# A change to a kernel

A Trainium2 kernel in Tile. Each change is traced through the code before it is run; then its result is given, and at the end why.

## The reference

~~~python
import numpy as np
import jax
import jax.numpy as jnp
def _softmax(x, axis=-1):
    return jax.nn.softmax(x, axis=axis)
def _gelu(x):
    return jax.nn.gelu(x, approximate=True)
def _silu(x):
    return jax.nn.silu(x)
def _sigmoid(x):
    return jax.nn.sigmoid(x)
def _layernorm(x, axis=-1, eps=1e-5):
    m = jnp.mean(x, axis=axis, keepdims=True)
    v = jnp.var(x, axis=axis, keepdims=True)
    return (x - m) / jnp.sqrt(v + eps)
def _scatter_add(tgt, idx, src, axis=0):
    return tgt.at[idx].add(src)
def _segment_sum(src, seg, n):
    return jax.ops.segment_sum(src, seg, n)
kernel_name = 'mk_adj_preln_d1_adj_256_c98efe'
def setup_inputs(seed: int = 0):
    np.random.seed(seed)
    _w = jnp.asarray
    def _rec_inputs():
        import jax
        import jax.numpy as jnp
        _gk = jax.random.key(seed)
        x = 7.22e-05 + 1 * jax.random.normal(jax.random.fold_in(_gk, 1), (32, 512, 256), jnp.float32)
        _w = (1.0 + jnp.arange(512, dtype=jnp.float32)) ** -0.5
        _w = _w / _w.mean()
        _pij = jnp.clip(0.0625 * _w[:, None] * _w[None, :], 0.0, 1.0)
        _a = jax.random.uniform(jax.random.fold_in(_gk, 2), (32, 512, 512)) < _pij
        _a = jnp.logical_or(_a, jnp.swapaxes(_a, -1, -2))
        _a = jnp.logical_or(_a, jnp.eye(512, dtype=bool))
        _af = _a.astype(jnp.float32)
        adj = _af
        return x, adj
    x, adj = _rec_inputs()
    def _L0_gnn_setup():
        import jax, jax.numpy as jnp
        import numpy as np
        from jax import lax
        DIM = 256
        EPS = 1e-05
        def _bn(h, g, b, m, v):
            scale = g / jnp.sqrt(v + EPS)
            return h * scale[None, :, None] + (b - m * scale)[None, :, None]
        def _conv1d(h, w, pad):
            return lax.conv_general_dilated(h, w, window_strides=(1,), padding=[(pad, pad)], dimension_numbers=('NCH', 'OIH', 'NCH'))
        key = jax.random.key(seed)
        ks = jax.random.split(key, 16)
        bs, n, d = (16, 2048, DIM)
        s = 0.05
        return {'x': jax.random.normal(ks[0], (bs, n, d), jnp.float32), 'mask': jnp.ones((bs, n, n), jnp.float32), 'w_se': jax.random.normal(ks[1], (3, d), jnp.float32) * s, 'b_se': jnp.zeros((3,), jnp.float32), 'conv1_w': jax.random.normal(ks[2], (d, d, 1), jnp.float32) * s, 'bn1_g': jnp.ones((d,), jnp.float32), 'bn1_b': jnp.zeros((d,), jnp.float32), 'bn1_m': jnp.zeros((d,), jnp.float32), 'bn1_v': jnp.ones((d,), jnp.float32), 'conv2_w': jax.random.normal(ks[3], (d, d, 17), jnp.float32) * s, 'bn2_g': jnp.ones((d,), jnp.float32), 'bn2_b': jnp.zeros((d,), jnp.float32), 'bn2_m': jnp.zeros((d,), jnp.float32), 'bn2_v': jnp.ones((d,), jnp.float32), 'w_msg': jax.random.normal(ks[4], (d, d), jnp.float32) * s, 'b_msg': jnp.zeros((d,), jnp.float32), 'w_ih': jax.random.normal(ks[5], (3 * d, 2 * d), jnp.float32) * s, 'b_ih': jnp.zeros((3 * d,), jnp.float32), 'w_hh': jax.random.normal(ks[6], (3 * d, d), jnp.float32) * s, 'b_hh': jnp.zeros((3 * d,), jnp.float32)}
    _L0_gnn_all = _L0_gnn_setup()
    _L0_gnn_in = {k: v for k, v in _L0_gnn_all.items() if k in ('w_se', 'b_se', 'conv1_w', 'bn1_g', 'bn1_b', 'bn1_m', 'bn1_v', 'conv2_w', 'bn2_g', 'bn2_b', 'bn2_m', 'bn2_v', 'w_msg', 'b_msg', 'w_ih', 'b_ih', 'w_hh', 'b_hh', )}
    del _L0_gnn_all
    return {
        "x": x,
        "adj": adj,
        "L0_gnn_w_se": _L0_gnn_in["w_se"],
        "L0_gnn_b_se": _L0_gnn_in["b_se"],
        "L0_gnn_conv1_w": _L0_gnn_in["conv1_w"],
        "L0_gnn_bn1_g": _L0_gnn_in["bn1_g"],
        "L0_gnn_bn1_b": _L0_gnn_in["bn1_b"],
        "L0_gnn_bn1_m": _L0_gnn_in["bn1_m"],
        "L0_gnn_bn1_v": _L0_gnn_in["bn1_v"],
        "L0_gnn_conv2_w": _L0_gnn_in["conv2_w"],
        "L0_gnn_bn2_g": _L0_gnn_in["bn2_g"],
        "L0_gnn_bn2_b": _L0_gnn_in["bn2_b"],
        "L0_gnn_bn2_m": _L0_gnn_in["bn2_m"],
        "L0_gnn_bn2_v": _L0_gnn_in["bn2_v"],
        "L0_gnn_w_msg": _L0_gnn_in["w_msg"],
        "L0_gnn_b_msg": _L0_gnn_in["b_msg"],
        "L0_gnn_w_ih": _L0_gnn_in["w_ih"],
        "L0_gnn_b_ih": _L0_gnn_in["b_ih"],
        "L0_gnn_w_hh": _L0_gnn_in["w_hh"],
        "L0_gnn_b_hh": _L0_gnn_in["b_hh"],
    }
def reference(x, adj, L0_gnn_w_se, L0_gnn_b_se, L0_gnn_conv1_w, L0_gnn_bn1_g, L0_gnn_bn1_b, L0_gnn_bn1_m, L0_gnn_bn1_v, L0_gnn_conv2_w, L0_gnn_bn2_g, L0_gnn_bn2_b, L0_gnn_bn2_m, L0_gnn_bn2_v, L0_gnn_w_msg, L0_gnn_b_msg, L0_gnn_w_ih, L0_gnn_b_ih, L0_gnn_w_hh, L0_gnn_b_hh):
    import jax
    import jax.numpy as jnp
    def _L0_gnn_ref(x, mask, w_se, b_se, conv1_w, bn1_g, bn1_b, bn1_m, bn1_v, conv2_w, bn2_g, bn2_b, bn2_m, bn2_v, w_msg, b_msg, w_ih, b_ih, w_hh, b_hh):
        import jax, jax.numpy as jnp
        import numpy as np
        from jax import lax
        DIM = 256
        EPS = 1e-05
        def _bn(h, g, b, m, v):
            scale = g / jnp.sqrt(v + EPS)
            return h * scale[None, :, None] + (b - m * scale)[None, :, None]
        def _conv1d(h, w, pad):
            return lax.conv_general_dilated(h, w, window_strides=(1,), padding=[(pad, pad)], dimension_numbers=('NCH', 'OIH', 'NCH'))
        d = x.shape[-1]
        xc = jnp.transpose(x, (0, 2, 1))
        h = _bn(_conv1d(xc, conv1_w, 0), bn1_g, bn1_b, bn1_m, bn1_v)
        h = jax.nn.relu(h)
        h = _bn(_conv1d(h, conv2_w, 8), bn2_g, bn2_b, bn2_m, bn2_v)
        x_conv = jnp.transpose(jax.nn.relu(h + xc), (0, 2, 1))
        s = x @ w_se.T + b_se
        sq = jnp.sum(s * s, axis=-1)
        dist = sq[:, :, None] + sq[:, None, :] - 2.0 * jnp.einsum('bnd,bmd->bnm', s, s)
        A = jnp.exp(-dist) * mask
        msg = jax.nn.relu(x @ w_msg.T + b_msg)
        x_nmp = jnp.einsum('bnm,bmd->bnd', A, msg)
        x_in = jnp.concatenate([x_conv, x_nmp], axis=-1)
        gi = x_in @ w_ih.T + b_ih
        gh = x @ w_hh.T + b_hh
        gi_r, gi_z, gi_n = (gi[..., :d], gi[..., d:2 * d], gi[..., 2 * d:])
        gh_r, gh_z, gh_n = (gh[..., :d], gh[..., d:2 * d], gh[..., 2 * d:])
        r = jax.nn.sigmoid(gi_r + gh_r)
        z = jax.nn.sigmoid(gi_z + gh_z)
        nn_ = jnp.tanh(gi_n + r * gh_n)
        return (1.0 - z) * nn_ + z * x
    h = jnp.maximum(_layernorm(x, axis=-1), 0.0)
    x = x + _L0_gnn_ref(h, adj, L0_gnn_w_se, L0_gnn_b_se, L0_gnn_conv1_w, L0_gnn_bn1_g, L0_gnn_bn1_b, L0_gnn_bn1_m, L0_gnn_bn1_v, L0_gnn_conv2_w, L0_gnn_bn2_g, L0_gnn_bn2_b, L0_gnn_bn2_m, L0_gnn_bn2_v, L0_gnn_w_msg, L0_gnn_b_msg, L0_gnn_w_ih, L0_gnn_b_ih, L0_gnn_w_hh, L0_gnn_b_hh)
    return x
~~~

## The kernel

This version passes the check below. Parts that the changes do not touch are left out, as marked.

~~~python
from contextlib import ExitStack
import concourse.bass as bass
import concourse.tile as tile
from concourse import mybir
from concourse.masks import make_identity
from concourse._compat import with_exitstack
F32 = mybir.dt.float32
BF16 = mybir.dt.bfloat16
AF = mybir.ActivationFunctionType
ALU = mybir.AluOpType
PSUM = bass.MemoryType.PSUM
P = 128
# ... lines 13 to 16 left out
    ("bn1_g", 2), ("bn2_g", 2), ("bn1_b", 2), ("bn2_b", 2),
    ("bn1_m", 2), ("bn2_m", 2), ("bn1_v", 2), ("bn2_v", 2),
    ("b_ih", 6), ("b_hh", 6),
]
_COL = {}
_NCOL = 0
for _n, _w in _VECS:
    _COL[_n] = _NCOL
    _NCOL += _w
from itertools import islice
# ... lines 27 to 33 stand in the diff
TURNED = 8
LEAD = 9
LONE = 6
HALF = 256
ORDER = (3, 0, 4, 2, 1)
GSCALE = (0.5, -0.5, -1.0 / 6.0, 1.0 / 6.0, 1.0)
@with_exitstack
def kernel_body(
    ctx: ExitStack,
    tc: tile.TileContext,
    x: bass.AP,
    adj: bass.AP,
    vecs: bass.AP,
    b_se: bass.AP,
    b_msg: bass.AP,
    w_se: bass.AP,
    w_msg: bass.AP,
    conv1_w: bass.AP,
    conv2_w: bass.AP,
    w_ih: bass.AP,
    w_hh: bass.AP,
    out: bass.AP,
):
    nc = tc.nc
    B, N, D = x.shape
    NT = N // P
    ND = D // P
    NH, NZ, RV = ND * UG, 2 * ND * UG, ND * (UG + 1)
    def sizes(g):
        nu = STARTS[g + 1] - STARTS[g]
        return nu, ND * nu, 2 * ND * nu, ND * (nu + 1)
    now = 0.0
    LAG = 0.17
    BUSY = 0.5
    HAND = 0.04
    MADE, BORN = {}, {}
    def region(a):
        step = a.ap[0][0]
        size = 1 + sum((c - 1) * s for s, c in a.ap[1:])
        if a.tensor.name in ON_PSUM:
            return 0, P, 0, N
# ... lines 75 to 81 stand in the diff
                yield k, end
    def released(name):
        return max([BORN.get(name, 0.0), *MADE.get(name, {}).values()])
    def done(*tiles):
        at = 0.0
        for a in tiles:
            for k, end in met(a.tensor.name, region(a)):
                if k[4]:
                    at = max(at, end + HAND)
        return at
    def after(who, outs, ins):
# ... lines 93 to 97 left out
        for a in outs:
            at = max(at, BORN.get(a.tensor.name, 0.0))
# ... lines 100 to 112 left out
    class Pool:
        def __init__(self, pool, bufs, on_dram=False, on_psum=False):
# ... lines 115 to 117 left out
        def tile(self, shape, dtype, **more):
            t = self.pool.tile(shape, dtype, **more)
            self.made.append(t.tensor.name)
            BORN[t.tensor.name] = self.born
            if self.on_psum:
                ON_PSUM.add(t.tensor.name)
            if self.on_dram:
                ON_DRAM.add(t.tensor.name)
            elif "name" in more:
                ring = self.rings.setdefault(more["name"], [])
                n = more.get("bufs", self.bufs)
                if len(ring) >= n:
                    BORN[t.tensor.name] = released(ring[-n]) + HAND
                ring.append(t.tensor.name)
            return t
        def over(self):
            return max(map(released, self.made)) + HAND
        def free(self, name, bufs=None):
            ring, n = self.rings.get(name, []), bufs or self.bufs
            return released(ring[-n]) + HAND if len(ring) >= n else 0.0
    ON_DRAM, ON_PSUM = set(), set()
    def pool_of(where, name, bufs, **more):
        pool = where.enter_context(tc.tile_pool(name=name, bufs=bufs, **more))
        return Pool(pool, bufs, more.get("space") == bass.MemoryType.DRAM, more.get("space") == PSUM)
    const = pool_of(ctx, "const", 1)
    front = pool_of(ctx, "front", 2)
    cv = pool_of(ctx, "cv", 1)
    dram = pool_of(ctx, "dram", 1, space=bass.MemoryType.DRAM)
# ... lines 146 to 151 left out
    def elements(t):
        n = 1
        for k in t.shape[1:]:
# ... lines 155 to 157 left out
    class Engine:
# ... lines 159 to 161 left out
        def dma_start(self, dst, src, **more):
            run = 4 * min(dst.ap[-1][1], src.ap[-1][1])
            name = "P" if self.name == "POOL" else "H"
            lanes = LANES.setdefault(name, [0.0] * 8)
            at = max(self.free, after("DMA", [dst], [src]), lanes[0])
# ... lines 167 to 172 left out
            flow = (self.free + (2.6 if name == "P" else 1.85), 4 * elements(dst) * dst.shape[0] / rate)
            FLOW.append(flow)
# ... lines 175 to 208 left out
        now = max(now, after("PE", [out], ins)) + took
        more = 0.15 if took < 0.1 and elements(out) > P else 0.0
        note("PE", [out], ins, now + 0.163 + more)
    def matmul(ps, lhsT, rhs, **more):
        nonlocal narrow
        few = lhsT.shape[0] < 32
        on_pe(ps, [lhsT, rhs], (0.065 if few else max(0.2235, 0.005 + elements(ps) / 600.0)) + 0.1 * (few != narrow))
        narrow = few
        nc.tensor.matmul(ps, lhsT, rhs, **more)
# ... lines 218 to 226 left out
        nc.tensor.matmul(ps, a, identb, start=True, stop=True)
# ... lines 228 to 252 left out
    def settle_stores():
        while STORES:
            STORES.pop(0)()
    XS, HT, HB, HR, HR_AT, HG, XN, XR = {}, {}, {}, {}, {}, {}, {}, {}
# ... lines 257 to 262 left out
    begun = told = 0
# ... lines 264 to 273 left out
    def load(b, xs=None):
# ... lines 275 to 277 left out
        NORM_AT[b] = done(XS[b])
    def row_free():
        return len(HTS) < 2 or not (HTS[-2] in HR or HTS[-2] is None and turning)
# ... lines 281 to 283 left out
    def load_row(b):
        if b not in HR and row_free():
            HTS.append(b)
            settle_stores()
            HR[b] = front.tile([P, ND, N], F32, name="hT", bufs=2)
            sp.dma_start(HR[b], HD[b])
            HR_AT[b] = done(HR[b])
    def load_graph(b):
        if b < B and b not in HG and begun > b:
            settle_stores()
            HG[b] = front.tile([P, ND, N], F32, name="hTg", bufs=1)
            sp.dma_start(HG[b], HD[b])
    def load_gates(b):
        if b >= B or b in HB:
            return
        settle_stores()
        HB[b] = late.tile([P, ND, N], F32, name="hTb", bufs=2)
        sp.dma_start(HB[b], HD[b])
        HB_AT[b] = done(HB[b])
    def load_conv(b):
        if b < B and b not in XC and evacuated.get(b, 1e9) <= now:
            XC[b] = late.tile([P, ND, N], F32, name="xconv", bufs=2)
            sp.dma_start(XC[b], CD[b])
            XC_AT[b] = done(XC[b])
    def residual(b):
        if b not in XC or b in RES or now < max(XC_AT.get(b, 1e9), HB_AT.get(b, 1e9)):
            return
        dve.tensor_tensor(XC[b], XC[b], HB[b], op=ALU.add)
# ... lines 312 to 316 left out
    def load_sums(b):
        if b < B and b not in XN:
            settle_stores()
# ... lines 320 to 322 left out
            XN_AT[b] = done(XN[b])
    prep_ctx = ExitStack()
    prep = pool_of(prep_ctx, "prep", 1)
# ... lines 326 to 329 left out
    w1 = const.tile([P, ND, D], F32, name="w1")
    sp.dma_start(w1, conv1_w)
    wraw = prep.tile([P, ND, 2, 3, 3, D], F32, name="wraw")
    pool.memset(wraw[:, :, 0, 0, 0, :], 0.0)
    wflat = wraw.rearrange("p i a b c o -> p i (a b c) o")
    wmsg = const.tile([P, ND, D + 3], F32, name="wmsg")
    bmsg = const.tile([P, D + 3], F32, name="bmsg")
# ... lines 337 to 342 left out
    def rsqrt(dst, var):
        n = dst.shape[-1]
        t = front.tile([P, 4], F32, name="veps")
        dve.tensor_scalar(t[:, :n], var, EPS, None, op0=ALU.add)
# ... lines 347 to 351 left out
    def bn_affine(rs):
# ... lines 353 to 355 left out
        dve.tensor_tensor(sc, g, rs, op=ALU.mult)
        t = const.tile([P, 2 * ND], F32, name="bn_t")
        dve.tensor_tensor(t, m, sc, op=ALU.mult)
        dve.tensor_tensor(sh, bb, t, op=ALU.subtract)
# ... lines 360 to 362 left out
        return h1[:, : Q * sizes(g)[3]].rearrange("p (q i v) -> p q i v", q=Q, i=ND)
    def zeros(g):
        at = input_of(g)
        for b in range(B + 1):
            v = U * b - STARTS[g]
            if 0 <= v <= sizes(g)[0]:
                pool.memset(at[:, : Q if v == sizes(g)[0] else LEAD, :, v : v + 1], 0.0)
                if v > 0:
                    pool.memset(at[:, Q - 1 : Q, :, v - 1 : v], 0.0)
    zeros(0)
# ... lines 373 to 385 stand in the diff
                m = self.masks[b, c] = front.tile([P, N], F32, name="m_sb", bufs=4)
                rows = adj[b].rearrange("(k i) m -> i k m", i=32)
                if b < TURNED:
                    sp.dma_start(m, adj[b, c * P : (c + 1) * P, :])
                for g in range(P // 32 if b >= TURNED else 0):
                    at = c * P + 32 * g
                    sp.dma_start(
                        m[32 * g : 32 * g + 32, :].rearrange("i (k j) -> i k j", j=32),
                        rows[:, :, at : at + 32],
# ... lines 395 to 397 left out
    def norm(b):
        xs = XS[b]
        st = front.tile([P, NT, 6], F32, name="st")
        mv = front.tile([P, NT, 2], F32, name="mv")
        rstd = front.tile([P, NT], F32, name="rstd")
        shift = front.tile([P, NT], F32, name="shift")
        step = NT // 2 if b == 0 else NT
        for c in range(NT):
# ... lines 406 to 409 left out
            if c % 2:
                yield done(rstd) + 0.3 if c == NT - 1 and b != 1 else 0.0
        for c0 in range(0, NT, step):
            k = slice(c0, c0 + step)
            dve.scalar_tensor_tensor(
                shift[:, k], mv[:, k, 0], -1.0, rstd[:, k], op0=ALU.mult, op1=ALU.mult
            )
            if b != 1:
                scaled.add(b)
            yield dve.free + 0.2 if b != 1 else 0.0
            for c in range(c0, c0 + step):
                if b == 0 and c % 2:
                    dve.tensor_scalar(
                        xs[:, c, :], xs[:, c, :], rstd[:, c : c + 1], shift[:, c : c + 1],
                        op0=ALU.mult, op1=ALU.add,
# ... lines 425 to 427 left out
                act.activation(
                    xs[:, c, :], xs[:, c, :], AF.Identity if b < TURNED else AF.Relu,
                    bias=shift[:, c : c + 1], scale=rstd[:, c : c + 1],
                )
                if c % 2 and c < NT - 1:
                    yield act.free + LAG if b != 1 else 0.0
    def norm_some(b):
        if now < NORM_AT[b] or b in scaled and act.free > now + BUSY:
            return False
        NORM_AT[b] = next(NORMS[b], NORM_AT[b])
        if NORMS[b].gi_frame is None:
# ... lines 439 to 441 left out
    def norm_t(b, d):
        xn = XS[b]
        if d == 0:
            settle_stores()
            HT[b] = front.tile([P, ND, N], F32, name="hT", bufs=2)
        ps = bank()
        for c in range(NT):
            turn(ps[:, c * P : (c + 1) * P], xn[:, c, d * P : (d + 1) * P])
        act.activation(HT[b][:, d, :], ps, AF.Relu)
        if d == ND - 1:
            XS.pop(b)
            if b < DIRECT:
                HG[b] = HT[b]
            store_at(act.free + 0.4, HD[b], HT[b])
    def conv1(g, b, o):
        hT = HT[b] if g == 0 else HR[b]
        v0, at = U * b - STARTS[g], input_of(g)
# ... lines 459 to 461 left out
        ps = bank()
# ... lines 463 to 467 left out
        parts = [
            (slice(LEAD, Q), first, full - first, Q * first),
            (slice(0, LEAD), max(first, 1), min(last + 1, U) - max(first, 1), Q * max(first, 1) - LEAD),
        ]
        for q, v, k, n in parts:
            src = bass.AP(ps.tensor, ps.offset + n - n0, [ps.ap[0], (1, LEAD), (Q, k)])
            act.activation(
                at[:, q, o, v0 + v : v0 + v + k], src, AF.Relu,
                bias=bn1_sh[:, o : o + 1], scale=bn1_sc[:, o : o + 1],
            )
        if last == U:
            act.activation(
                at[:, LEAD : LEAD + N - Q * full, o, v0 + full], ps[:, Q * full - n0 : n1 - n0],
                AF.Relu, bias=bn1_sh[:, o : o + 1], scale=bn1_sc[:, o : o + 1],
            )
    def fives(src, n, rv, new, again=None):
        flat = src.rearrange("p q e -> p (q e)")
        def get(k, some=n):
            return src[:, k : k + 3 * some - 2 : 3, :]
        def sub(dst, a, b):
            if n == 2 and a > 2:
                dve.tensor_tensor(dst, over(a), get(b) if b < 3 else over(b), op=ALU.subtract)
                return
            some = n if a < 3 else n - 1
            dve.tensor_tensor(dst[:, :some, :], get(a, some), get(b, some), op=ALU.subtract)
            if a > 2:
                at = [src[:, 3 * n - 3 + b, :], flat[:, (b - 3) * rv + 1 : (b - 2) * rv + 1]]
                dve.tensor_tensor(
                    dst[:, some, :], flat[:, (a - 3) * rv + 1 : (a - 2) * rv + 1], at[b > 2],
                    op=ALU.subtract,
                )
        def over(k):
            e = src[:, k, :]
            return bass.AP(e.tensor, e.offset, [e.ap[0], (1 - 3 * rv, 2), (1, rv)])
        def less2(dst, a, b):
            dve.scalar_tensor_tensor(dst, a, -2.0, b, op0=ALU.mult, op1=ALU.add)
        d1 = new()
        sub(d1, 3, 1)
        yield d1
        t = new()
        sub(t, 2, 0)
        yield None
        less2(t, t, d1)
        yield t
        if not again:
            t = new()
        sub(t, 4, 2)
        yield None
        less2(t, d1, t)
        yield t
        f2 = new()
        sub(f2, 3, 2)
        yield None
        t = new()
# ... lines 522 to 525 left out
        less2(f2, get(1), f2)
        yield f2
    def fives_alone(src, n, rv, t):
        flat = src.rearrange("p q e -> p (q e)")
        def each(op, ks):
            for m, some in ((slice(0, n - 1), None), (n - 1, flat)):
                def part(k):
                    if k is None:
                        return t[:, m, :]
                    if some is None or k < 3:
                        return src[:, k : k + 3 * n - 5 : 3, :] if some is None else src[:, 3 * n - 3 + k, :]
                    return flat[:, (k - 3) * rv + 1 : (k - 2) * rv + 1]
                op(t[:, m, :], *[part(k) for k in ks])
        def whole(op, ks):
            op(t, *[t if k is None else src[:, k : k + 3 * n - 2 : 3, :] for k in ks])
        def minus(a, b):
            op = lambda dst, x, y: dve.tensor_tensor(dst, x, y, op=ALU.subtract)
            (each if max(k for k in (a, b) if k is not None) > 2 else whole)(op, (a, b))
        def times(by):
            op = lambda dst, x, y: dve.scalar_tensor_tensor(dst, x, by, y, op0=ALU.mult, op1=ALU.add)
            def run(a, b):
                (each if max(k for k in (a, b) if k is not None) > 2 else whole)(op, (a, b))
# ... lines 548 to 554 left out
        ):
            for k, (op, a, b) in enumerate(steps):
                op(a, b)
                yield t if k == len(steps) - 1 else None
    def phases(name, n, rv, bufs):
        t = cv.tile([P, n * RV], F32, name=name, bufs=bufs)
        return t[:, : n * rv].rearrange("p (q e) -> p q e", e=rv)
    def x1_of(where, rv):
        t = where.tile([P, 6 * RV], F32, name="x1", bufs=1)
        return t[:, : 6 * rv].rearrange("p (q e) -> p q e", e=rv)
    def operands(g):
        rv = sizes(g)[3]
        h = h1[:, : Q * rv].rearrange("p (q e) -> p q e", q=Q)
        if g == 0:
            more = iter([cv, prep] * 2)
            firsts = fives(h, 6, rv, lambda: x1_of(next(more), rv), again=True)
        else:
            firsts = fives_alone(h, 6, rv, x1_of(cv, rv))
        for x1 in firsts:
            yield None
            if x1 is not None:
                yield from fives(x1, 2, rv, lambda: phases("x2", 2, rv, 6))
    def ends(x2, rv):
        xd = phases("xd", 2, rv, 2)
        d0 = x2[:, 0, :]
        d02 = bass.AP(d0.tensor, d0.offset, [d0.ap[0], (1, 2), (1, rv)])
        dve.tensor_tensor(
            xd, d02, x2[:, 1:2, :].to_broadcast([P, 2, rv]), op=ALU.subtract
# ... lines 583 to 602 stand in the diff
    FIRST_FAST = 0
    W_BASE, taken = [], 0
    def new_w():
        nonlocal taken
        taken += 1
        return cv.tile([P, ND, D], F32, name="w", bufs=RING)
    def store_w(dst, src):
        later(act.free + 0.3, lambda: pool.dma_start(dst, src))
    def store_sum(dst, a, b):
        def first():
            end = pool.dma_start(dst, a)
            later(end + 4.0, lambda: pool.dma_start(dst, b, accum_op=ALU.add))
# ... lines 615 to 658 stand in the diff
                WS.append(w)
                W_AT.append(act.free + LAG)
                yield 0.0
    def weights_again():
        for m in range(25, 25 * NG):
            W_BASE.append(taken)
            w = {}
            for k in (1,) if m % 25 == LONE else (2, 0, 1):
                yield
                w[k] = new_w()
                sp.dma_start(w[k], WD[m % 25][:, k])
            WS.append(w)
            W_AT.append(done(*(w.values() if isinstance(w, dict) else [w])))
    again = weights_again()
    def load_weights(done):
        while len(WS) >= 25 and taken < done + RING and next(again, 0) is None:
# ... lines 675 to 679 left out
    def sum_all(to=1e9):
        nonlocal summed_to
        while SUMS and summed_to < to:
            summed_to += 1
            SUMS.pop(0)[1]()
    def summed(g):
        nonlocal read
        y = None
        _, nh, nz, _ = sizes(g)
        def columns(name, **more):
            return cv.tile([P, NZ], F32, name=name, **more)[:, :nz]
        def add(dst, a, b, op=ALU.add):
            SUMS.append((sums_at, lambda: dve.tensor_tensor(dst, a, b, op=op)))
        def onto(f, z, op=ALU.add):
            SUMS.append((
                sums_at, lambda: dve.tensor_tensor(y[:, :, f], y[:, :, f], z, op=op)
            ))
        def more(dst, a, k, b, op=ALU.add):
            SUMS.append((
                sums_at, lambda: dve.scalar_tensor_tensor(dst, a, k, b, op0=ALU.mult, op1=op)
            ))
        def both(dst, ps):
            nonlocal bank_at, sums_at
            if len(ps) == 1:
                act.activation(dst, ps[0], AF.Copy)
            else:
                for k, half in enumerate(ps):
                    n = half.shape[-1]
                    act.activation(dst[:, k * n : (k + 1) * n], half, AF.Copy)
# ... lines 709 to 711 left out
        for j1 in ORDER:
# ... lines 713 to 722 left out
            add(z[:, 0, :], z[:, 0, :], n3)
# ... lines 724 to 732 left out
            add(n2, n1, n2, ALU.subtract)
            more(n1, n1, 2.0, n2, ALU.subtract)
            add(zends, zends, n1[:, None, :].to_broadcast([P, 2, nz]))
            more(z[:, 1, :], n3, 2.0, n2)
            read = summed_to + len(SUMS)
            if j1 == 3:
                def first(z=z):
                    nonlocal y
                    y = cv.tile([P, 9 * NZ], F32, name="y")[:, : 9 * nz].rearrange("p (e f n) -> p e f n", e=3, f=3)
                    for f in range(3):
                        later(dve.free + 0.1, lambda f=f: act.activation(
                            y[:, :, f], z, AF.Copy, scale=float(1 << f)
                        ))
                SUMS.append((None, first))
            elif j1 in (0, 4):
                onto(j1 // 2, z)
            else:
                for f in range(3):
                    onto(f, z, ALU.subtract if (f, j1) == (1, 2) else ALU.add)
        SUMS.append((sums_at, lambda: EVAC.extend(
            (dve.free + 0.3, y, g, b, o) for b in batches(g) for o in range(ND)
# ... lines 754 to 756 left out
    def batches(g):
        return range(STARTS[g] // U, (STARTS[g + 1] - 1) // U + 1)
    def evacuate():
# ... lines 760 to 763 left out
        nu, nh, _, _ = sizes(g)
        v0 = U * b - STARTS[g]
        first, last = max(0, -v0), min(U, nu - v0)
        c = o * nu + v0 + first
        ys = y.rearrange("p e f (h n) -> p (e f) h n", h=2)
        if g == 0 and b < 2:
# ... lines 770 to 772 left out
            for dst, src in (
                (XC[b][:, o, : Q * full].rearrange("p (u h k) -> p k h u", h=2, k=9), ys[:, :, :, c : c + full]),
                (XC[b][:, o, Q * full :], ys[:, : N - Q * full, 0, c + full]),
            ):
                act.activation(
                    dst, src, AF.Identity, bias=bn2_sh[:, o : o + 1], scale=bn2_sc[:, o : o + 1]
# ... lines 779 to 783 left out
        act.activation(
            part.rearrange("p (u h k) -> p k h u", h=2, k=9),
            ys[:, :, :, c : c + last - first],
            AF.Identity, bias=bn2_sh[:, o : o + 1], scale=bn2_sc[:, o : o + 1],
        )
        PARTS.append(1e9)
# ... lines 790 to 805 left out
    def all_operands():
        for g in range(NG):
            yield from operands(g)
    xs = all_operands()
    def operand_some():
# ... lines 811 to 815 left out
        got = next(xs)
        if got is not None:
            X2.append(got)
            X_AT.append(dve.free + LAG)
# ... lines 820 to 823 left out
    def prepare_some():
# ... lines 825 to 827 left out
        prepare_at = next(prepare)
        return True
    def convolution():
        nonlocal at_product, cps, wide, in_product, pair
        def product(ps, *terms, clear=(True, True)):
            for o in range(ND):
                pairs = [
                    (w[k][:, i, o * P : (o + 1) * P], t[:, at + i * (nu + 1) : at + i * (nu + 1) + nu])
                    for k, t, at in terms
                    for i in range(ND)
                ]
                for n, (lhsT, rhs) in enumerate(pairs):
                    matmul(
                        ps[:, o * nu : (o + 1) * nu], lhsT, rhs,
                        start=(n == 0 and clear[o]), stop=(n == len(pairs) - 1),
                        skip_group_check=True,
                    )
        done = None
        def hand():
            nonlocal done, in_product
            in_product = False
            if done is not None:
                got, done = done, None
                sums.send(got)
        for g in range(NG):
            sums = summed(g)
            next(sums)
            nu, nh, nz, rv = sizes(g)
            if g == 1:
                first_ctx.close()
                cps = pool_of(ctx, "cps2", 1, space=PSUM)
                pair = [cps.tile([P, N], F32, name=f"ps_c{k}") for k in range(2)]
                matmul(pair[1][:, :NH], ident, h1[:, :NH], start=True, stop=True)
                wide = True
            for n in range(25):
                at_product = m = 25 * g + n
# ... lines 864 to 869 stand in the diff
                    late_pools()
                yield lambda: len(X2) > m and len(WS) > m
                for k in (m, m + 1):
                    if 25 <= k < len(X2) and k not in XD and k % 25 != LONE:
                        XD[k] = ends(X2[k], sizes(k // 25)[3])
                        X_AT[k] = dve.free + LAG
                yield max(X_AT[m], W_AT[m], bank_at if g > 0 else 0.0)
                if exp_waits:
                    yield lambda: not exp_waits
                    yield bank_at
# ... lines 880 to 890 stand in the diff
                    if n == LONE:
                        for k in range(2):
                            product(ps[k], (1, x2[:, 1 - k, :], k), clear=(True, False))
                    else:
                        product(ps[0], (2, x2[:, 1, :], 0), clear=(True, False))
                        act.activation(ps[1], ps[0], AF.Copy)
                        yield act.free + LAG
                        load_weights(W_BASE[m] + 1)
                        for k in range(2):
                            product(ps[k], (k, XD[m][:, k, :], 0), clear=(False, False))
                        del XD[m]
                WS[m] = X2[m] = None
                done = ps if g > 0 else [ps]
                if g > 0:
                    later(now + 0.3, hand)
                at_product = m + 1
                yield now
                if g > 0:
                    yield lambda: done is None
            hand()
    def late_pools():
# ... lines 912 to 914 left out
        late.born = prep.over()
        whh = late.tile([P, ND, 3 * D], F32, name="whh")
        wih = late.tile([P, 2 * ND, 3 * D], F32, name="wih")
        sp.dma_start(whh, w_hh)
        sp.dma_start(wih, w_ih)
        wsum = late.tile([P, 3, 3, D], F32, name="wsum")
        tsum = [
            [late.tile([P, n, HALF], F32, name=f"t{k}_{j}") for j, n in enumerate((2, 1, 1))]
# ... lines 923 to 925 left out
    def weight_sums():
        for k, w in enumerate((whh, wih[:, :ND], wih[:, ND:])):
            a11, a12 = w[:, 0, :D], w[:, 1, :D]
            a21, a22 = w[:, 0, D : 2 * D], w[:, 1, D : 2 * D]
            s1, s2, s4 = (wsum[:, k, j, :] for j in range(3))
            dve.tensor_tensor(s1, a21, a22, op=ALU.add)
            dve.tensor_tensor(s2, s1, a11, op=ALU.subtract)
            dve.tensor_tensor(s4, a12, s2, op=ALU.subtract)
            dve.tensor_tensor(a21, a11, a21, op=ALU.subtract)
# ... lines 935 to 938 left out
    def data_sums(b):
        for source, steps in enumerate(((0, 1), (2,))):
            step = T_STEP.get((b, source), 0)
# ... lines 942 to 945 left out
            if sums_free[n > 1] != b or (HB_AT, RES, XN_AT)[k].get(b, 1e9) > now:
# ... lines 947 to 949 left out
            if n == 0:
                dve.tensor_tensor(
                    t13, t[:, :, HALF:], t[:, 0, :].rearrange("p (h n) -> p h n", h=2),
                    op=ALU.subtract,
                )
            elif n == 1:
                dve.tensor_tensor(t2[:, 0], t[:, 1, HALF:], t13[:, 0], op=ALU.subtract)
            else:
                dve.tensor_tensor(t4[:, 0], t[:, 1, :HALF], t2[:, 0], op=ALU.subtract)
            T_STEP[b, source] = step + 1
            if k > 0:
                T_AT[b, n, source] = dve.free + 0.3
    def messages(b, msg, c):
        ps = bank()[:, : D + 3]
        matmul_sum(ps, [(HG[b][:, i, c * P : (c + 1) * P], wmsg[:, i, :]) for i in range(ND)])
        dve.tensor_tensor(msg[:, c, : D + 3], ps, bmsg, op=ALU.add)
        if c % 2:
# ... lines 967 to 972 stand in the diff
        parts = front.tile([P, NT, 3, 4], BF16, name="parts", bufs=1)
        dve.scalar_tensor_tensor(sq[:, :, :3], s, -1.0, s, op0=ALU.mult, op1=ALU.mult)
        dve.tensor_reduce(v[:, :, 3:4], sq[:, :, :3], axis=mybir.AxisListType.X, op=ALU.add)
        dve.tensor_copy(parts[:, :, 0, :], v)
        dve.tensor_tensor(sq, v, parts[:, :, 0, :], op=ALU.subtract)
        dve.tensor_copy(parts[:, :, 1, :], sq)
        dve.tensor_tensor(parts[:, :, 2, :], sq, parts[:, :, 1, :], op=ALU.subtract)
        dve.tensor_copy(
            augl[:, :, :27].rearrange("p c (k m i) -> p c k m i", k=3, i=3),
            parts[:, :, None, :, :3].to_broadcast([P, NT, 3, 3, 3]),
        )
        dve.tensor_copy(
            augr[:, :, 0, :27].rearrange("p c (k m i) -> p c k m i", k=3, i=3),
            parts[:, :, :, None, :3].to_broadcast([P, NT, 3, 3, 3]),
        )
        dve.tensor_copy(augr[:, :, 0, 27:30], parts[:, :, :, 3])
        dve.tensor_copy(augr[:, :, 1:, :], augr[:, :, :1, :].to_broadcast([P, NT, 3, 32]))
    def factors_t():
        settle_stores()
        ps = bank()
        turn_parts(ps[:, :P], gr.augl.rearrange("p c k -> p (c k)"))
        act.activation(gr.left, ps[:, :P], AF.Copy)
        ps = bank()
        for c in range(NT):
            turn_parts(ps[:, c * P : (c + 1) * P], gr.augr[:, c].rearrange("p r k -> p (r k)"))
        act.activation(gr.rightb, ps, AF.Copy)
    def kernel_exp(at, msg):
        nonlocal exp_waits
# ... lines 1001 to 1006 left out
        for c in range(NT):
            k = slice(32 * c, 32 * c + 30)
            matmul(
                pss[c], gr.left[k, :], gr.rightb[k, :], start=True, stop=True,
                tile_position=(32 * c, 0),
            )
        for c in range(NT):
            act.activation(at[:, c, :], pss[c], AF.Exp, scale=2.0, bias=msg[:, c, D + 3 :])
    def masked(b, at, c):
        if (b, c) not in gr.masks:
            gr.ask(NT * b + c + 1 - gr.asked)
        if b < TURNED:
            m, ps = gr.masks.pop((b, c)), bank()
            for k in range(NT):
                turn(ps[:, k * P : (k + 1) * P], m[:, k * P : (k + 1) * P])
            part = at[:, :, c * P : (c + 1) * P]
            dve.tensor_tensor(part, ps.rearrange("p (k n) -> p k n", k=NT), part, op=ALU.mult)
            later(now + 1.0, lambda: gr.ask(1))
            return
        dve.transpose(gr.right, gr.masks.pop((b, c)))
        if c > 0:
            gr.ask(1)
        dve.tensor_tensor(at[:, c, :], gr.right, at[:, c, :], op=ALU.mult)
    def gather(b, msg, at, d):
        ps = bank()
        matmul_sum(ps, [(msg[:, c, d * P : (d + 1) * P], at[:, c, :]) for c in range(NT)])
        sums = gr.right if d == 0 else at[:, 0, :]
        act.activation(sums, ps, AF.Copy)
# ... lines 1035 to 1037 left out
    def blocks(t, rows, o):
        for g in range(P // 32):
            at = o * P + 32 * g
            sp.dma_start(
                t[32 * g : 32 * g + 32, :].rearrange("i (k j) -> i k j", j=32),
                rows[:, :, at : at + 32],
# ... lines 1044 to 1048 left out
    def begin(b):
        nonlocal begun, turning
        if b >= TURNED:
# ... lines 1052 to 1055 left out
            yield done(XD_[b])
# ... lines 1057 to 1059 left out
            yield max(done(xb), front.free("hT", 2))
            yield row_free
            HTS.append(None)
            settle_stores()
            HT[b] = front.tile([P, ND, N], F32, name="hT", bufs=2)
            turning = True
            for o in range(ND):
                dve.transpose(HT[b][:, o, :], xb[:, o, :])
# ... lines 1068 to 1070 left out
            pool.dma_start(HD[b], HT[b])
            begun, turning = b + 1, False
# ... lines 1073 to 1080 left out
        HTS.append(None)
        turning = True
        for d in range(ND):
            yield gps.free("ps_g")
            norm_t(b, d)
            if d == ND - 1:
                begun, turning = b + 1, False
                if b < 2 or G <= b < TURNED - 1:
                    load(b + (G if b < 2 else 2))
            yield now
    def rows(g, b):
        nonlocal made, made_at
        for o in range(ND):
            yield gps.free("ps_g")
            conv1(g, b, o)
            if o == ND - 1 and b == batches(g)[-1]:
                made, made_at = g + 1, act.free + LAG
            yield now
        HT.pop(b, None)
# ... lines 1100 to 1152 left out
    def gates(b):
# ... lines 1154 to 1167 left out
        def products(ps, o, g, ks, then=None, of=None, clear=True):
            sources = ((whh, 0), (wih, 0), (wih, ND))
            of = of or ks
            for k in ks:
                w, at = sources[k]
                for i in range(ND):
                    matmul(
                        ps, w[:, at + i, cols(o, g)], hT[:, i, :] if k == 0 else x_in[2 * k - 2 + i],
                        start=(clear and k == of[0] and i == 0), stop=(k == of[-1] and i == ND - 1),
                        skip_group_check=True,
# ... lines 1178 to 1220 left out
        def store(y, o, s):
            for g in range(P // 32):
                at = slice(32 * g, 32 * g + 32)
                dst = OB[b][:, s.start // 32 : s.stop // 32, o * P + 32 * g : o * P + 32 * g + 32]
                src = y[at, s].rearrange("i (k j) -> i k j", j=32)
# ... lines 1226 to 1254 left out
        def unit(o):
# ... lines 1256 to 1273 left out
            halves, r_made = [], []
# ... lines 1275 to 1300 left out
            if fast:
# ... lines 1302 to 1406 left out
                def new(k, i, end, ps_h=ps_h, o=o):
                    matmul(
                        ps_h, wih[:, k * ND + i, cols(o, 2)], x_in[2 * k + i],
                        start=False, stop=end, skip_group_check=True,
                    )
# ... lines 1412 to 1421 left out
            if not fast:
# ... lines 1423 to 1425 left out
                if o == 0:
                    ps_h = acc.tile([P, N], F32, name="ps_acc")
                    yield from products(ps_h, o, 2, (0,), lambda: hidden_half(ps_h))
                    yield lambda: RES.get(b, 1e9) < 1e9
                    yield RES[b]
                    x_in.extend([XC[b][:, i, :] for i in range(ND)] + [XN[b][:, d, :] for d in range(ND)])
                yield from products(ps_r, o, 0, (1, 2), reset, (0, 2))
                if ps_h is None and not is_last(o):
                    ps_h = acc.tile([P, N], F32, name="ps_acc")
                    yield from products(ps_h, o, 2, (0,), lambda: hidden_half(ps_h))
                if ps_h is not None:
                    reset_later(ps_h)
                else:
                    parts = []
                    for s in (slice(0, N - P), slice(N - P, N)):
                        ps = acc.tile([P, N], F32, name="ps_acc")
                        parts.append((ps, s))
                        for i in range(ND):
                            matmul(
                                ps[:, s], whh[:, i, cols(o, 2)], hT[:, i, s],
                                start=(i == 0), stop=(i == ND - 1), skip_group_check=True,
# ... lines 1447 to 1452 left out
                yield from products(ps_z, o, 1, (0, 1, 2), update)
            if o == 0:
                load_gates(b + 1)
            if not is_last(o):
                reset_hidden()
                yield hidden_at
                yield from products(
# ... lines 1460 to 1463 left out
            for ps, s in parts:
                for j in range(2 * ND):
                    matmul(
                        ps[:, s], wih[:, j, cols(o, 2)], x_in[j][:, s],
                        start=False, stop=(j == 2 * ND - 1), skip_group_check=True,
# ... lines 1469 to 1472 left out
        for o in range(ND):
            yield from unit(o)
    turn_of = 0
    def sum_some():
        if not SUMS:
            return False
        if EVAC if SUMS[0][0] is None else SUMS[0][0] > max(now, dve.free) + 0.1:
# ... lines 1480 to 1482 left out
    def norm_ahead():
        for b in list(NORMS)[:2]:
            if begun > 0 and (b < G or told >= b - 4) and norm_some(b):
# ... lines 1486 to 1503 left out
    def fill(lean=False):
        while LATER and LATER[0][0] <= now:
# ... lines 1506 to 1514 left out
        while not lean and dve.free < now + 1.5 and background():
            pass
    def all_graphs():
        for b in range(B):
            yield from graph(b)
    def all_begins():
        for b in range(G, B):
            yield lambda: b in XS and not rows_wait
            yield from begin(b)
    rows_wait = turning = False
    def all_rows():
# ... lines 1526 to 1533 stand in the diff
                    freed >= g - 1 and begun > b and not turning and at_product >= 25 * g - 4
                    and (b in HR or row_free())
                )
                if b == batches(g)[0]:
                    zeros(g)
                rows_wait = True
                yield front.free("hT", 2) - 0.5
                yield lambda: row_in(b)
                if b + 1 in batches(g) and b + 1 < begun:
                    later(max(now + 2.5, front.free("hT", 2) - 0.5), lambda b=b: load_row(b + 1))
                yield HR_AT[b]
                yield from rows(g, b)
                del HR[b]
                rows_wait = b + 1 in HR
    def all_gates():
        yield lambda: late is not None
        for b in range(B):
            yield from gates(b)
    streams = {
        "rows": (all_rows(), 1e9, -2.0),
# ... lines 1554 to 1601 left out
    now = max(5.0, done(ident))
    keep_warm(16)
    load(0)
    while 0 in NORMS:
        NORM_AT[0] = next(NORMS[0], -1.0)
# ... lines 1607 to 1610 left out
    for _ in range(NT // 2):
        NORM_AT[1] = next(NORMS[1])
    bn1_sc, bn1_sh, bn2_sc, bn2_sh = bn_affine(bn_rs)
    brz = const.tile([P, 2 * ND], F32, name="brz")
    dve.tensor_tensor(
        brz, vec[:, _COL["b_ih"] : _COL["b_ih"] + 2 * ND], vec[:, _COL["b_hh"] : _COL["b_hh"] + 2 * ND],
        op=ALU.add,
    )
    dve.tensor_scalar(brz, brz, 0.5, None, op0=ALU.mult)
    bn = const.tile([P, ND], F32, name="bn")
    dve.tensor_scalar(
        bn, vec[:, _COL["b_hh"] + 2 * ND : _COL["b_hh"] + 3 * ND], 0.5, None, op0=ALU.mult
# ... lines 1623 to 1625 left out
    for b in (2, 3):
        at = (b - 2) * NT * D
        load(b, spare[:, at : at + NT * D].rearrange("p (c d) -> p c d", d=D))
    sp.dma_start(wmsg[:, :, :D], w_msg)
    sp.dma_start(wmsg[:, :, D:], w_se)
# ... lines 1631 to 1667 left out
_OUT = ((32, 512, 256), "float32")
# ... lines 1669 to 1673 left out
def kernel(**inputs):
# ... lines 1675 to 1696 left out
    for name, a in sent.items():
        a = _np.ascontiguousarray(a)
        arrays[f"in_{name}_dram"] = a
        args.append(nc.dram_tensor(f"in_{name}_dram", a.shape, _mybir.dt.from_np(a.dtype), kind="ExternalInput").ap())
    shape, dtype = _OUT
    args.append(nc.dram_tensor("out_0_dram", shape, _mybir.dt.from_np(_np.dtype(dtype)), kind="ExternalOutput").ap())
# ... lines 1703 to 1706 left out
~~~

## The check

Each version is built for the chip and then run in the instruction-level simulator with its race detector on. The run must end, and the outputs must be finite and agree with the reference within bounds. A version can fail by a data race, a semaphore race, a deadlock, NaN or inf, wrong values, a read of memory that it has not written, or a refusal by the build. The simulator fills memory that was never written with NaN and refuses most reads of bytes that still belong to an earlier tile. Tile gives a tile its slot at its first write; tiles of one tag take their slots in the order in which the code first writes them, while other ready work may be reordered; a deadlock over slots is found when the kernel is built.

## Change 1, to the kernel above

~~~diff
--- before.py
+++ after.py
@@ -27,7 +27,7 @@
 G = 4
 U = 29
 Q = 18
-STARTS = (0, 116, 252, 388, 523, 658, 793, 928)
+STARTS = (0, 87, 228, 368, 508, 648, 788, 928)
 NG = len(STARTS) - 1
 UG = max(j - i for i, j in zip(STARTS, STARTS[1:]))
 PER = (STARTS[-1] - STARTS[1]) / (NG - 1) / U
@@ -75,7 +75,8 @@
         if a.tensor.name in ON_DRAM or step == 0:
             return 0, 1, a.offset, a.offset + size + step * (a.ap[0][1] - 1)
         p, f = divmod(a.offset, step)
-        return p, p + a.ap[0][1], f, f + size
+        n = 2 if a.dtype == BF16 else 4
+        return p, p + a.ap[0][1], n * f, n * (f + size)
     def met(name, r):
         for k, end in MADE.get(name, {}).items():
             if k[0] < r[1] and r[0] < k[1] and k[2] < r[3] and r[2] < k[3]:
@@ -373,13 +374,14 @@
     class Graphs:
         def __init__(self):
             self.masks, self.asked = {}, 0
-            self.augr = front.tile([P, NT, 4, 32], BF16, name="augr", bufs=1)
+            self.right = front.tile([P, N], F32, name="right", bufs=1)
+            halves = self.right.bitcast(BF16)
+            self.augr = halves[:, :N].rearrange("p (c r k) -> p c r k", c=NT, r=4)
+            self.rightb = halves[:, N:]
             self.augl = front.tile([P, NT, 32], BF16, name="augl", bufs=1)
             pool.memset(self.augr, 0.0)
             pool.memset(self.augl, 0.5)
             self.left = front.tile([P, P], BF16, name="left", bufs=1)
-            self.rightb = front.tile([P, N], BF16, name="rightb", bufs=1)
-            self.right = front.tile([P, N], F32, name="right", bufs=1)
         def ask(self, more):
             for k in range(self.asked, min(self.asked + more, NT * B)):
                 b, c = k // NT, k % NT
@@ -583,20 +585,28 @@
         )
         return xd
     WD = [dram.tile([P, 3, ND, D], F32, name=f"wd{n}") for n in range(25)]
-    def taps_of(get, new, inplace):
+    def taps_of(src, new, inplace, parts):
+        def get(k, s):
+            return src[:, s, k] if len(src.shape) == 4 else src[:, s, :, k]
         t = new()
-        dve.scalar_tensor_tensor(t, get(1), 2.0, get(0), op0=ALU.mult, op1=ALU.add)
-        dve.scalar_tensor_tensor(t, get(2), 4.0, t, op0=ALU.mult, op1=ALU.add)
+        for s in parts:
+            dve.scalar_tensor_tensor(t[:, s], get(1, s), 2.0, get(0, s), op0=ALU.mult, op1=ALU.add)
+            dve.scalar_tensor_tensor(t[:, s], get(2, s), 4.0, t[:, s], op0=ALU.mult, op1=ALU.add)
+            yield None
         yield t
-        yield get(0)
-        yield get(2)
+        yield get(0, slice(0, 2 * ND))
+        yield get(2, slice(0, 2 * ND))
         t = new()
-        dve.tensor_tensor(t, get(0), get(1), op=ALU.subtract)
-        dve.tensor_tensor(t, t, get(2), op=ALU.add)
+        for s in parts:
+            dve.tensor_tensor(t[:, s], get(0, s), get(1, s), op=ALU.subtract)
+            dve.tensor_tensor(t[:, s], t[:, s], get(2, s), op=ALU.add)
+            yield None
         yield t
-        s = t if inplace else new()
-        dve.scalar_tensor_tensor(s, get(1), 2.0, t, op0=ALU.mult, op1=ALU.add)
-        yield s
+        u = t if inplace else new()
+        for s in parts:
+            dve.scalar_tensor_tensor(u[:, s], get(1, s), 2.0, t[:, s], op0=ALU.mult, op1=ALU.add)
+            yield None
+        yield u
     WS, W_AT = [], []
     RING = 6
     PLAIN = 1
@@ -615,44 +625,34 @@
         later(act.free + 0.3, first)
     def weights_first():
         nonlocal copies
-        outer = [
-            taps_of(
-                lambda k, i=i: wraw[:, i, :, :, k, :],
-                lambda i=i: prep.tile([P, 2, 3, D], F32, name=f"g{i}", bufs=1),
-                True,
+        outer = taps_of(
+            wraw.rearrange("p i a b c o -> p (i a) b c o"),
+            lambda: prep.tile([P, 2 * ND, 3, D], F32, name="g", bufs=1),
+            True, (slice(0, ND), slice(ND, 2 * ND)),
+        )
+        yield done(wraw) - 2.0
+        for j1 in ORDER:
+            g = next(outer)
+            while g is None:
+                yield 0.0
+                g = next(outer)
+            inner = taps_of(
+                g, lambda: prep.tile([P, 2 * ND, D], F32, name="gg", bufs=2),
+                False, (slice(0, 2 * ND),),
             )
-            for i in range(ND)
-        ]
-        for j1 in ORDER:
-            g = []
-            for i, o in enumerate(outer):
-                if j1 == ORDER[0]:
-                    yield done(wraw) - 2.0
-                g.append(next(o))
-                yield 0.0
-            inner = [
-                taps_of(
-                    lambda k, i=i: g[i][:, :, k, :],
-                    lambda i=i: prep.tile([P, 2, D], F32, name=f"gg{i}", bufs=2),
-                    False,
-                )
-                for i in range(ND)
-            ]
             for j2 in ORDER:
-                gg = []
-                for i in range(ND):
-                    gg.append(next(inner[i]))
+                gg = next(inner)
+                while gg is None:
                     yield 0.0
+                    gg = next(inner)
                 copies = True
                 yield dve.free + 0.1
                 copies = False
                 W_BASE.append(taken)
                 w = [new_w(), new_w()]
                 for k in range(2):
-                    for i in range(ND):
-                        act.activation(
-                            w[k][:, i, :], gg[i][:, k, :], AF.Copy, scale=GSCALE[j1] * GSCALE[j2]
-                        )
+                    half = gg.rearrange("p (i a) o -> p i a o", a=2)[:, :, k, :]
+                    act.activation(w[k], half, AF.Copy, scale=GSCALE[j1] * GSCALE[j2])
                     store_w(WD[len(WS)][:, k], w[k])
                 if len(WS) != LONE:
                     store_sum(WD[len(WS)][:, 2], w[0], WD[len(WS)][:, 1])
@@ -864,6 +864,8 @@
                 if n == 6:
                     yield lambda: not EVAC
                 load_weights(W_BASE[m] if m < len(W_BASE) else taken)
+                if m == 4:
+                    yield lambda: begun >= G
                 if m == 24:
                     yield lambda: len(WS) >= 25
                 if late is None and len(WS) >= 25 and len(X2) >= 25 and begun >= TURNED and gathered >= DIRECT and prep.over() <= now + 1.0:
@@ -880,11 +882,20 @@
                 w, x2 = WS[m], X2[m]
                 if g == 0:
                     ps = cps.tile([P, N], F32, name="ps_c")[:, :nz]
-                    d0, d1, d2 = (x2[:, 0, :], 0), (x2[:, 1, :], 0), (x2[:, 0, :], 1)
-                    product(ps[:, :nh], *[(0, *d0)][n == LONE :], (1, *d1))
-                    hand()
-                    yield now
-                    product(ps[:, nh:], *[(0, *d1)][n == LONE :], (1, *d2))
+                    for o in range(ND):
+                        pairs = [(k, i) for k in range(n == LONE, 2) for i in range(ND)]
+                        for k, i in pairs:
+                            t = x2[:, k, i * (nu + 1) : i * (nu + 1) + nu]
+                            matmul(
+                                bass.AP(ps.tensor, ps.offset + o * nu, [ps.ap[0], (nh, 2), (1, nu)]),
+                                w[k][:, i, o * P : (o + 1) * P],
+                                bass.AP(t.tensor, t.offset, [t.ap[0], (1 - rv if k else rv, 2), (1, nu)]),
+                                start=(k, i) == pairs[0], stop=(k, i) == pairs[-1],
+                                skip_group_check=True,
+                            )
+                        if o == 0:
+                            hand()
+                            yield now
                 else:
                     in_product = True
                     ps = [bank_[:, :nh] for bank_ in pair]
@@ -967,6 +978,7 @@
             m = msg[:, c - 1 : c + 1, :D]
             later(dve.free + 0.3, lambda: act.activation(m, m, AF.Relu))
     def factors(msg):
+        settle_stores()
         augl, augr, v = gr.augl, gr.augr, msg[:, :, D:]
         s = v[:, :, :3]
         sq = front.tile([P, NT, 4], F32, name="sq", bufs=1)
@@ -1526,8 +1538,9 @@
         nonlocal rows_wait
         for b in range(G):
             yield from begin(b)
-            yield done(HT[b])
-            yield from rows(0, b)
+            if b in batches(0):
+                yield done(HT[b])
+                yield from rows(0, b)
         for g in range(1, NG):
             for b in batches(g):
                 yield lambda: (
~~~

### Trace

1. The hunks in order.
 - `STARTS` becomes `(0, 87, 228, 368, 508, 648, 788, 928)`. This alters `UG`, `RV`, `NH`, `NZ` and which batches belong to each group.
 - `region` scales its offsets to bytes. It feeds only the time estimates.
 - `Graphs.__init__` turns `augr` and `rightb` into BF16 views of the F32 tile `right`. Two tiles of 1024 B disappear.
 - `taps_of` and `weights_first` handle both `i` halves in one tile: `g` [P,4,3,256] bufs 1 and `gg` [P,4,256] bufs 2.
 - `convolution` gains a wait at `m == 4` on `begun >= G`.
 - The group 0 product uses two-window operands in the bank of `ps_c`.
 - `factors` begins with `settle_stores()`.
 - `all_rows` calls `rows(0, b)` only for `b in batches(0)`.

2. Group sizes. The differences are 87, 141, 140, 140, 140, 140, 140, so `UG` = 141, `NH` = 282, `NZ` = 564, `RV` = 284. A group 0 result is `nz` = 4·87 = 348 fp32 and later halves are at most 282, so each fits a bank of 512 fp32. `RV` grows from 274 to 284: `y` grows by 9·20·4 = 720 B and `x2` by 6·2·10·4 = 480 B, while the graph tiles save 2048 B. The full SBUF total cannot be formed from the printed lines, and the growth is small.

3. Batches. `batches(0)` is 0..2, `batches(1)` is 87//29 = 3 to 227//29 = 7, and the last is 27..31. In `zeros(0)` v takes 0, 29, 58 and 87 = nu, so the final column is cleared. In `zeros(1)` v is 0, 29, 58, 87, 116, and column 141 belongs to batch 7 (columns 116 to 144), the same kind of cut as the earlier 252. The clipping lines of `conv1` are left out.

4. Batch 3 in `all_rows`. Does skipping `rows(0, 3)` lose its data? `norm_t` stores to `HD[b]` through `store_at`. Group 1 reads `HR[b]`, loaded after `settle_stores()` and only with `begun > b`. `HT[3]` stays in the dictionary until `rows(1, 3)` pops it, and group 1 does not read it. That path holds.

5. The `m == 4` wait. Does it close a cycle in the generators? `begun` reaches 4 in `begin(3)`, which `all_rows` runs right after `rows(0, 2)`. For batch 3 the printed part of `begin` asks only for `gps.free("ps_g")`; its first lines are left out. Nothing printed in it asks for a later product. The owner of `spare`, where batches 2 and 3 are loaded, is left out. The wait only delays `m == 4`, so no hang is shown.

6. Weight taps. `wraw.rearrange("p i a b c o -> p (i a) b c o")` has five dims, so `get` returns `src[:, s, :, k]`, formerly `wraw[:, i, :, :, k, :]`. The inner source has four dims, so `src[:, s, k]` equals the old `g[i][:, :, k, :]`. The order of yields stays 3, 0, 4, 2, 1. `None` values are consumed by both `while` loops. In-place `u[:, s]` reads `t[:, s]` element by element. `gg.rearrange("p (i a) o -> p i a o", a=2)[:, :, k, :]` has shape [P,2,256], matching `w[k]`.
 The second `g` tile is first written after all five inner steps of j1 = 3, so its single slot has no pending later reader. The gate on `wraw` is now passed once; the DMAs that fill it are left out.

7. Group 0 product with nu = 87, rv = 176, nh = 174. For k = 0 the moving step is rv: windows `x2[:,0]` and `x2[:,1]`, the old d0 and d1. For k = 1 the step is 1 − 176 from `x2[:,1]`, landing on `x2[:,0]` plus 1, the old d2. The output windows start at o·87 and 174 + o·87. For n = 6 = `LONE`, `range(True, 2)` leaves k = 1.
 Each o opens with `start`. The Trainium skill (PSUM) states that `first_mm` clears the bank's written bits and not its data. The o = 0 sums are complete by then, and o = 1 overwrites its own columns. The values are as before.

8. The shared `right`. Bytes 0..1023 of a partition are `augr` [4,4,32] BF16 and bytes 1024..2047 are `rightb`. The sequence for one graph is `factors` (writes `augr`), `factors_t` (reads it, writes `rightb`), `kernel_exp` (reads `rightb`), `masked` (for later batches writes `right`), and `gather` with d = 0 (writes all of `right`). Could a deferred store of the sums see the next graph's `augr`? Lines 1035 to 1037 are left out, but `factors` now issues pending stores before its first write, and Tile orders the accesses of one tile.

9. Who writes every column of `augr`? `factors` writes `augr[:, :, 0, :27]` and `augr[:, :, 0, 27:30]`. Columns 30 and 31 were zero only through the one `pool.memset(self.augr, 0.0)`. That memset now lasts only until the first `gather`: `sums = gr.right if d == 0` followed by `act.activation(sums, ps, AF.Copy)` overwrites them with fp32 sums. From the second graph on they hold halves of fp32 numbers.

10. Which halves? Column 30 of block c is BF16 index 128c + 30, the low half of fp32 element 64c + 15. Those 16 bits are mantissa bits of a sum, effectively arbitrary. As BF16, their eight exponent bits are all ones about once in 256. With 4 blocks and 128 partitions there are 512 such values, about two NaN per graph, over 31 later graphs. Column 31 is the high half, an ordinary finite number.

11. Where do they go? `dve.tensor_copy(augr[:, :, 1:, :], augr[:, :, :1, :].to_broadcast(...))` copies all 32 columns. `turn_parts` takes all 128 columns, and its printed matmul has `a` as the stationary operand and `identb` as the moving one. Row m of the result depends on column m alone, so rows 32r + 30 fill with NaN. `act.activation(gr.rightb, ps, AF.Copy)` writes those rows. `kernel_exp` reads `slice(32 * c, 32 * c + 30)`, which excludes rows 30 and 31. The output therefore stays right, but NaN passes through a DVE copy, a matmul and a ScalarE copy.

12. Weighing. The products, taps and regrouping close on the printed lines. The remaining fault is the lost zero in columns 30 and 31 of `augr`. It is practically certain to make NaN within the first few graphs after the first. It never reaches the output, so it fails only if non-finite intermediates are reported. The forecast is a failure by NaN on the way, with a pass as the main alternative.

Verdict before the run: it produces NaN or inf (chance of passing: 36 in 100).

### Result

The version produced NaN or inf.

~~~text
NonfiniteError: right_262 has 12 nan elements, 0.0244140625%
~~~

## Trying a fix

Steps 9 to 11 found it. The 12 NaN of `right_262` at 0.0244140625% imply 49152 elements, 128·4·3·32, the size of `augr[:, :, 1:, :]`: likely four bad sources copied three times. Columns 30 and 31 need zeros in every `factors`; narrowing the copy leaves NaN for `turn_parts`.

~~~diff
--- before.py
+++ after.py
@@ -999,4 +999,5 @@
         )
         dve.tensor_copy(augr[:, :, 0, 27:30], parts[:, :, :, 3])
+        pool.memset(augr[:, :, 0, 30:], 0.0)
         dve.tensor_copy(augr[:, :, 1:, :], augr[:, :, :1, :].to_broadcast([P, NT, 3, 32]))
     def factors_t():
~~~

Each graph now writes all 32 columns of block row 0 before the broadcast copy spreads them to rows 1 to 3, so no half of an old sum survives into `turn_parts`. The patch takes no space. Tile orders the memset after the last read of `right` and before the copy. The extra instruction moves the time estimates and may shift the interleaving of streams. Later groups and the gates, not yet reached, are the larger risk. Chance of passing: 80 in 100.

The patched version passed the check.

The run confirms that the rewritten columns remove the NaN; the patched version was not run on a chip. The patch cures the fault and keeps the shared tile. The one-time fill stays in `__init__` but no longer suffices: each graph adds a Pool memset between DVE writes, and the broadcast copy waits for it. It could stand earlier in `factors`. "Columns 30 and 31 need zeros": any finite value would do, since `kernel_exp` skips their rows.

## Why change 1 failed

The deciding rule comes from the code: once other data has overwritten a constant's bytes, the constant must be written again before it is next read. In the passing kernel `augr` was a tile of its own, so the single memset in `__init__` lasted. On a chip the results would stand, because the rows made from the padding columns are never read by `kernel_exp`; only the checker objects.

The trace in hindsight. Step 9 decided it, by asking who writes columns 30 and 31 after the first `gather`. Step 10's estimate of about two NaN per graph, 512/256, fits the likely four source values. Step 11 named the copy at which the message arises; the matmul and ScalarE copy it follows further were not reached.

The result settles the doubt in step 12, whether non-finite intermediates are reported. Steps 3, 5, 6 and 8 leaned in part on left-out lines (the clipping in `conv1`, the start of `begin`, the DMAs that fill `wraw`, the stores after `gather`). The patched version passes with those lines unchanged, and no second fault showed.

To carry over. When a buffer that was initialised once becomes a view of a tile that other code overwrites each iteration, list the elements that the per-iteration writes leave out, padding columns included, and check who rewrites them before the next read that covers them. Reused fp32 bytes read as BF16 can be NaN even though the fp32 values are finite.
